# A change to a kernel

A Trainium2 kernel in raw Bass. Each change is traced through the code before it is run; then its result is given, and at the end why.

## The inputs

From the reference program:

~~~python
kernel_name = 'mk_xattn_seq_d4_seqx_r4_a7e5f8'
~~~

The reference program's inputs, by name, type and shape:

~~~text
x: float32 [16, 128, 256]
ctx_1024: float32 [16, 128, 256]
itok_BxS2_4_31999: int32 [16, 128]
ctxb_2048x64: float32 [16, 128, 64]
mask_BxSxS2_fk0: float32 [16, 128, 128]
L0_xattn_Wq: float32 [256, 256]
L0_xattn_bq: float32 [256]
L0_xattn_Wk: float32 [256, 256]
L0_xattn_bk: float32 [256]
L0_xattn_Wv: float32 [256, 256]
L0_xattn_bv: float32 [256]
L0_xattn_Wo: float32 [256, 256]
L0_xattn_bo: float32 [256]
L0_xattn_Wg: float32 [256, 256]
L0_xattn_bg: float32 [256]
L0_xattn_W1: float32 [1024, 256]
L0_xattn_b1: float32 [1024]
L0_xattn_W2: float32 [256, 1024]
L0_xattn_b2: float32 [256]
L0_xattn_g1: float32 [256]
L0_xattn_be1: float32 [256]
L0_xattn_g2: float32 [256]
L0_xattn_be2: float32 [256]
L1_xattn_norm1_w: float32 [256]
L1_xattn_norm1_b: float32 [256]
L1_xattn_norm2_w: float32 [256]
L1_xattn_norm2_b: float32 [256]
L1_xattn_norm3_w: float32 [256]
L1_xattn_norm3_b: float32 [256]
L1_xattn_gamma1: float32 [256]
L1_xattn_gamma2: float32 [256]
L1_xattn_fc1_w: float32 [4, 256]
L1_xattn_fc1_b: float32 [4]
L1_xattn_fc2_w: float32 [256, 4]
L1_xattn_fc2_b: float32 [256]
L2_xattn_Wq: float32 [256, 256]
L2_xattn_bq: float32 [256]
L2_xattn_Wk: float32 [256, 256]
L2_xattn_bk: float32 [256]
L2_xattn_Wv: float32 [256, 256]
L2_xattn_bv: float32 [256]
L2_xattn_W1: float32 [1024, 256]
L2_xattn_b1: float32 [1024]
L2_xattn_W2: float32 [256, 1024]
L2_xattn_b2: float32 [256]
L2_xattn_ln_g: float32 [256]
L2_xattn_ln_b: float32 [256]
L3_xattn_A: float32 [64, 64]
L3_xattn_Bmat: float32 [256, 64]
L3_xattn_Cmat: float32 [64, 256]
L3_xattn_W_in: float32 [256, 256]
L3_xattn_b_in: float32 [256]
L3_xattn_W_qkv: float32 [768, 256]
L3_xattn_b_qkv: float32 [768]
L3_xattn_W_o: float32 [256, 256]
L3_xattn_b_o: float32 [256]
L3_xattn_W_prog: float32 [256, 64]
L3_xattn_b_prog: float32 [256]
L3_xattn_g1: float32 [256]
L3_xattn_beta1: float32 [256]
L3_xattn_g2: float32 [256]
L3_xattn_beta2: float32 [256]
~~~

## The kernel

This version passes the check below. Parts that the changes do not touch are left out, as marked.

~~~python
from contextlib import ExitStack
import concourse.bass as bass
from concourse import mybir
ALU = mybir.AluOpType
ACT = mybir.ActivationFunctionType
AX = mybir.AxisListType
F32 = mybir.dt.float32
P = 128
B = 16
D = 256
DC = D // P
FF = 1024
FC = FF // P
PAIR = 2
NT = B // PAIR
PT = PAIR * P
SS = 64
PP = 64
EPS = 1e-5
NEG = -1e9
COLS = {}
_at = 0
# ... lines 23 to 29 left out
NCOL = _at
ROWS = {n: k for k, n in enumerate(["bo_bg", "L0_b2", "n2w", "n2b_all", "gamma2", "n3w", "L2_g", "L2_b_b2", "L3_bo",
                                    "b_prog", "bg", "gamma1", "n3b", "L2_b2"])}
KEPT = 10
TENSOR_ORDER = """
# ... lines 35 to 80 left out
VECTOR_ORDER = """
# ... lines 82 to 154 left out
SCALAR_ORDER = """
# ... lines 156 to 179 left out
GPSIMD_ORDER = """
# ... lines 181 to 205 left out
LOAD_ORDER = """
# ... lines 207 to 209 left out
def parse(order):
    words = [word.split(".") for word in order.split()]
    return [(at[0], int(at[1:]), tuple(int(x) if x.isdigit() else x for x in step)) for at, *step in words]
PROGRAM = {"p": parse(TENSOR_ORDER), "d": parse(VECTOR_ORDER), "a": parse(SCALAR_ORDER), "g": parse(GPSIMD_ORDER)}
LOADS = [(at[0], int(at[1])) for at in (word.split(".") for word in LOAD_ORDER.split())]
def program(engine):
    return PROGRAM[engine]
def count(engine, *kinds):
    return {x: n + 1 for n, x in enumerate(x for x in program(engine) if x[2][0] in kinds)}
W_BANKS, S_BANKS = 4, 4
PROBS, TURNED, NORMED, MOMENTS = 6, 6, 3, 4
LAYER = {"A": "L0", "B": "L2", "C": "L3"}
KEYS = {"A": "H", "B": "J", "C": "K"}
QUERIES = {"A": "H", "B": "B", "C": "C"}
ROUNDS = [x for x in program("p") if x[2][0] == "score" and x[0] in LAYER]
FILLS = [x for x in program("p") if x not in set(ROUNDS)]
FILL_AT = {x: n for n, x in enumerate(FILLS)}
EMPTIED = {e: {x: n for n, x in enumerate(program(e)) if x in FILL_AT} for e in "da"}
ROUND_AT = {x: n for n, x in enumerate(ROUNDS)}
QUADS = [(s, i, 4 * (step[1] if len(step) > 1 else 0) + j) for s, i, step in ROUNDS for j in range(4)]
QUAD_AT = {x: n for n, x in enumerate(QUADS)}
MAXED, RSUMMED = count("d", "max"), count("d", "rec")
EXPED = {x: n + 1 for n, x in enumerate(x for x in program("a") if x[2][0] == "exp" and x[0] != "M")}
WEIGHED = count("g", "nrm")
STATED, NORM_AT = count("d", "stat"), count("d", "norm")
RSTD = count("g", "rstd")
JOBS = ("xb", "x2b", "x3b", "crg", "skip", "x5b", "x6b", "x7b")
SUMMED = count("g", *JOBS)
NORMS = [x for x in program("d") if x[2][0] == "norm"]
FIRST, SECOND = 64, 32
FIRST_FROM, SECOND_FROM = 67, 100
OCCUPIED = {("C", NT - 1, ("flip", "x6")): 14, ("C", NT - 1, ("q",)): 3, ("C", NT - 1, ("turn", 0)): 14,
# ... lines 242 to 244 left out
def network(nc, a, out):
    with ExitStack() as ctx:
        def sb(name, shape, dt=F32):
            return ctx.enter_context(nc.sbuf_tensor(name, shape, dt))
        def bank(name):
            return ctx.enter_context(nc.psum_tensor(name, [P, 512], F32))
        def sem(name):
            return ctx.enter_context(nc.semaphore(name))
        def weight(name, k, n):
            return sb(name, [P, k, n])
        wq = {l: weight(f"{l}_wq", DC, D) for l in ("L0", "L2", "L3")}
        wk = {l: weight(f"{l}_wk", DC, D) for l in ("L0", "L2", "L3")}
        wv = {l: weight(f"{l}_wv", DC, D) for l in ("L0", "L2", "L3")}
        wo = {l: weight(f"{l}_wo", DC, D) for l in ("L0", "L3")}
        wg = weight("L0_wg", DC, D)
        w1 = {l: weight(f"{l}_w1", DC, FF) for l in ("L0", "L2")}
        w2 = {l: weight(f"{l}_w2", FC, D) for l in ("L0", "L2")}
        fc1 = weight("L1_fc1", DC, 4)
        fc2 = sb("L1_fc2", [5, D])
        w_drive = weight("w_drive", DC, SS)
        b_drive = sb("b_drive", [SS, 1])
        bmat = weight("bmat", DC, SS)
        a_t = sb("a_t", [SS, SS])
        w_last = sb("w_last", [P, D])
        cols = sb("cols", [P, NCOL])
        fc1_b = sb("fc1_b", [4, 1])
        rows = sb("rows", [P, KEPT, D])
        ident = sb("ident", [P, P])
        masks = sb("masks", [P, 2])
        bk_half = sb("bk_half", [P, 2, 2, DC])
        bq_part = sb("bq_part", [P, 3, DC])
        causal = sb("causal", [P, P])
        half = sb("half", [P, PAIR])
        mean_w = sb("mean_w", [P, 1])
        means = sb("means", [P, B])
        zero = sb("zero", [SS, B])
        x_in = sb("x_in", [P, PAIR, D])
        c_in = sb("c_in", [P, PAIR, D])
        bias = sb("bias", [P, 2, PAIR, P])
        cT = sb("cT", [P, 2, DC, PT])
        n1T = sb("n1T", [P, DC, PT])
        n3T = sb("n3T", [P, 2, DC, PT])
        xn = sb("xn", [P, NORMED, PAIR, D])
        stats = sb("stats", [P, MOMENTS, PAIR, 6])
        moments = sb("moments", [P, MOMENTS, PAIR, 2])
        veps = sb("veps", [P, MOMENTS, PAIR])
        rstd = sb("rstd", [P, MOMENTS, PAIR])
        actT = {s: sb(f"{s}_actT", [P, DC, PT]) for s in "HAMBC"}
        qT = {s: sb(f"{s}_qT", [P, DC, PT]) for s in "ABC"}
        kT = {s: sb(f"{s}_kT", [P, DC, PAIR, 2, P]) for s in "AB"}
        k3T = sb("k3T", [P, DC, PT])
        vpad = {s: sb(f"{s}_vpad", [P, PAIR, 8, 48]) for s in "AB"}
        v3 = sb("v3", [P, PAIR, D])
        res = {s: sb(f"{s}_res", [P, PAIR, D]) for s in "AMBC"}
        cur = {s: sb(f"{s}_cur", [P, PAIR, D]) for s in "AB"}
        hidden = sb("hidden", [P, FC * PT])
        hT = hidden[:].rearrange("p (k t) -> p k t", k=FC)
        cr = sb("cr", [P, PAIR, D])
        crg = sb("crg", [P, PAIR, D])
        x4 = sb("x4", [P, 2, PAIR, D])
        v1 = sb("v1", [P, PAIR, 4])
        h4 = sb("h4", [5, PT])
        m_probs = sb("m_probs", [P, PAIR, P])
        m_probsT = sb("m_probsT", [P, PAIR, P])
        m_nmx, m_total, m_rtotal = sb("m_nmx", [P, PAIR]), sb("m_total", [P, PAIR]), sb("m_rtotal", [P, PAIR])
        probs = sb("probs", [P, PROBS * 4 * P])
        e_at = [probs[:, n * 4 * P:(n + 1) * 4 * P].rearrange("p (j k) -> p j k", j=4) for n in range(PROBS)]
        probsT = sb("probsT", [P, TURNED, 4, P])
        late = probsT[:, 0:2].rearrange("p r j k -> p (r j k)").rearrange("p (g d) -> p g d", g=4)
        nmx, total, rtotal = (sb(n, [P, PROBS, 4]) for n in ("nmx", "total", "rtotal"))
        x7_all = sb("x7_all", [P, B, D])
        u_all = sb("u_all", [SS, P, B])
        w_in = x7_all[:, B - DC:B, :]
        rows_apart = x7_all[:, 0:len(ROWS) - KEPT, :]
        w_state = probs[0:SS, 0:P * B].rearrange("p (t b) -> p t b", b=B)
        prog = x7_all[:, B // 2:B // 2 + 4, :].rearrange("p r d -> p (r d)").rearrange("p (b s) -> p b s", b=B)
        stT = hidden[:].rearrange("p (b t) -> p b t", b=B)
        s_bank = [bank(f"scores_bank_{n}") for n in range(S_BANKS)]
        w_bank = [bank(f"work_bank_{n}") for n in range(W_BANKS)]
        first_loaded, rows_loaded = sem("first_loaded"), sem("rows_loaded")
# ... lines 325 to 327 left out
        out_stored = sem("out_stored")
        set_up, set_up_dve, set_up_pe = sem("set_up"), sem("set_up_dve"), sem("set_up_pe")
        rows_ready = sem("rows_ready")
        filled = sem("filled")
# ... lines 332 to 340 left out
        def rows_over(name):
            return rows[:, ROWS[name]:ROWS[name] + 1, :].broadcast_to([P, PAIR, D])
        def row(name):
            n = ROWS[name]
            return rows[:, n, :] if n < KEPT else rows_apart[:, n - KEPT, :]
        def col(name, c):
            return cols[:, COLS[name] + c:COLS[name] + c + 1]
        def by_batch(d):
            return d[:].rearrange("p (b n) -> p b n", b=PAIR)
        def x7(i):
            return x7_all[:, PAIR * i:PAIR * i + PAIR, :]
        def bank_of(s, i, *step):
            return w_bank[FILL_AT[s, i, step] % W_BANKS]
        def filled_at(s, i, *step):
            return filled, FILL_AT[s, i, step] + 1
        def done(s, i, *step):
            if step == ("ct",):
                return ct_loaded[i % 2], 16 * (i // 2) + 16
            n = FILL_AT[s, i, step]
            return drained[n % W_BANKS], n // W_BANKS + 1
        def emptied_last(fills):
            out = []
            for e in "da":
                mine = [x for x in fills if x in EMPTIED[e]]
                if mine:
                    s, i, step = max(mine, key=EMPTIED[e].get)
                    out.append(done(s, i, *step))
            return out
        def done_sem(s, i, step):
            return drained[FILL_AT[s, i, step] % W_BANKS]
        def scored_at(s, i, q):
            return scored, QUAD_AT[s, i, q] // 4 + 1
        def normed_at(i, s, key, b=PAIR - 1):
            return normed, (NORM_AT[s, i, ("norm", key)] - 1) * PAIR + b + 1
        def summed_at(s, i, job):
            return summed, SUMMED[s, i, (job,)]
        def norm_slot(s, i, key):
            return xn[:, (NORM_AT[s, i, ("norm", key)] - 1) % NORMED]
        def stat_slot(s, i, key):
            return (STATED[s, i, ("stat", key)] - 1) % MOMENTS
        def quad_slot(s, i, q):
            return QUAD_AT[s, i, q] % PROBS
        def turn_slot(s, i, q):
            return probsT[:, QUAD_AT[s, i, q] % TURNED]
        def turn_before(s, i, q):
            n = QUAD_AT[s, i, q] - PROBS
            return QUADS[n] if n >= 0 else None
        def heads_of(s, q):
            if s == "C":
                return [(2 * b + c, b, c, None) for b in range(PAIR) for c in range(DC)]
            return [(2 * c + e, q // 4, c, e) for c in range(DC) for e in range(2)]
        FIRST_LOADS = [(ident[:], a["ident"]), (cols[:], a["cols"]), (masks[:], a["masks"]),
                       (wq["L0"][:], a["L0_wq"]), (wv["L0"][:], a["L0_wv"]), (wk["L0"][:], a["L0_wk"])]
        ROW_LOADS = [(rows[:].rearrange("p r d -> p (r d)"), a["rows"][:, 0:KEPT * D].broadcast_to([P, KEPT * D])),
                     (rows_apart.rearrange("p r d -> p (r d)"),
                      a["rows"][:, KEPT * D:len(ROWS) * D].broadcast_to([P, (len(ROWS) - KEPT) * D]))]
        L0_LOADS = [(fc1[:], a["L1_fc1"]), (fc1_b[:], a["fc1_b"]), (wo["L0"][:], a["L0_wo"]), (wg[:], a["L0_wg"]),
                    (w1["L0"][:], a["L0_w1"]), (w2["L0"][:], a["L0_w2"]),
                    (fc2[0:4, :], a["fc2"]), (fc2[4:5, :], a["fc2_b"])]
        REST_LOADS = [(w_in, a["L3_w_in"]), (bmat[:], a["L3_bmat"]), (causal[:], a["causal"]), (a_t[:], a["a_t"]),
                      (wk["L2"][:], a["L2_wk"]), (wv["L2"][:], a["L2_wv"]), (wk["L3"][:], a["L3_wk"]),
                      (wv["L3"][:], a["L3_wv"]),
                      (wq["L2"][:], a["L2_wq"]), (w1["L2"][:], a["L2_w1"]), (w2["L2"][:], a["L2_w2"]),
                      (wq["L3"][:], a["L3_wq"]), (wo["L3"][:], a["L3_wo"]), (w_last[0:SS, :], a["cmat"]),
                      (w_last[SS:P, :], a["wprog"]), (prog, a["prog"].rearrange("b s k -> s b k"))]
        block = ctx.enter_context(nc.Block())
        @block.sync
        def _(sp):
            def load_x(i):
                sp.dma_start(x_in[:], a["x"][bass.ds(i * PAIR, PAIR)].rearrange("b s d -> s b d"))\
                    .then_inc(x_loaded, 16)
            def load_c(i):
                sp.dma_start(c_in[:], a["ctx"][bass.ds(i * PAIR, PAIR)].rearrange("b s d -> s b d"))\
                    .then_inc(c_loaded, 16)
            def load_ct(i):
                sp.dma_start(cT[:, i % 2].rearrange("p c (b t) -> p (c b) t", b=PAIR), a["ctxT"][i])\
                    .then_inc(ct_loaded[i % 2], 16)
            def load_mask(i):
                sp.dma_start(bias[:, i % 2], a["mask"][bass.ds(i * PAIR, PAIR)].rearrange("b q k -> q b k"))\
                    .then_inc(mask_loaded, 16)
            load_x(0)
# ... lines 422 to 426 left out
            for t, src in ROW_LOADS:
                sp.dma_start(t, src).then_inc(rows_loaded, 16)
            for t, src in L0_LOADS:
                sp.dma_start(t, src).then_inc(l0_loaded, 16)
            for t, src in REST_LOADS:
# ... lines 432 to 455 left out
            for n in range(2 * NT):
                sp.wait_ge(last_added, n + 1)
                i, of = n % NT, slice(0, FIRST) if n < NT else slice(FIRST, FIRST + SECOND)
                sp.dma_start(out[bass.ds(i * PAIR, PAIR), of].rearrange("b s d -> s b d"), x7(i)[of]).then_inc(out_stored, 16)
            for j in (0, 1):
                sp.wait_ge(late_added, 2)
# ... lines 462 to 465 left out
        def _(pe):
            waited = {}
            def ready(of, n):
                if waited.get(of.name, 0) < n:
                    waited[of.name] = n
                    pe.wait_ge(of, n)
            def open_bank(s, i, step):
                n = FILL_AT[s, i, step]
                if n >= W_BANKS:
                    ready(drained[n % W_BANKS], n // W_BANKS)
                return w_bank[n % W_BANKS]
            def occupy(d, n, columns=P):
                for _ in range(n):
                    nc.tensor.matmul(d[0:32, 0:columns], wq["L0"][:, 0, 0:32], wk["L0"][:, 0, 0:columns], start=True,
                                     stop=True, skip_group_check=True)
# ... lines 481 to 502 left out
            def project(s, i, step, w, xT, m0=0):
                d = open_bank(s, i, step)
                for m in range(2):
                    for k in range(DC):
                        mm = nc.tensor.matmul(d[:, m * PT:m * PT + PT], w[:, k, (m0 + m) * P:(m0 + m) * P + P],
                                              xT[:, k, :], start=(k == 0), stop=(k == DC - 1))
                mm.then_inc(filled, 1)
            def project_rows(s, i, step, *terms):
                d = open_bank(s, i, step)
                for b in range(PAIR):
                    todo = [(xT[:, k, b * P:b * P + P], w[:, k, :]) for xT, w in terms for k in range(w.shape[1])]
                    for n, (xT, w) in enumerate(todo):
                        mm = nc.tensor.matmul(d[:, b * D:b * D + D], xT, w, start=(n == 0), stop=(n == len(todo) - 1))
                mm.then_inc(filled, 1)
            def scores(s, i, step):
# ... lines 518 to 535 left out
                                mm = nc.tensor.matmul(s_bank[g][:, at:at + P], qT["C"][of, c, b * P:b * P + P],
                                                      k3T[of, c, b * P:b * P + P], start=True, stop=True)
                else:
                    b = step[1]
                    for c in range(DC):
                        for g in range(4):
                            of = slice(32 * g, 32 * g + 32)
                            mm = nc.tensor.matmul(s_bank[g][:, c * 2 * P:(c + 1) * 2 * P],
                                                  qT[s][of, c, b * P:b * P + P],
                                                  kT[s][of, c, b].rearrange("p e t -> p (e t)"), start=True, stop=True)
                mm.then_inc(scored, 1)
            def mix(s, i, step):
# ... lines 548 to 553 left out
                for n in range(4):
                    for g in range(4):
                        j, b, c, e = tiles[g][n]
                        pT = turn_slot(s, i, first + g)[:, j, :]
                        if s == "C":
                            values = v3[:, b, (4 * c + g) * 32:(4 * c + g) * 32 + 32]
                            dst = d[32 * g:32 * g + 32, c * PT + b * P:c * PT + b * P + P]
                        else:
                            values = vpad[s][:, b, 4 * c + g, 16 * e:16 * e + 32]
                            dst = d[32 * g:32 * g + 32, c * P:c * P + P]
                        mm = nc.tensor.matmul(dst, values, pT, start=(e != 1), stop=(e != 0))
                mm.then_inc(filled, 1)
            pe.wait_ge(first_loaded, 16 * len(FIRST_LOADS))
            loaded = {"l0": False, "rest": False}
            def need(what):
                if not loaded[what]:
                    loaded[what] = True
                    if what == "l0":
                        pe.wait_ge(l0_loaded, 16 * len(L0_LOADS))
                    else:
                        pe.wait_ge(rest_loaded, 16 * len(REST_LOADS))
            def drive_weight():
                need("rest")
                d = s_bank[0]
                for m in range(DC):
                    for k in range(DC):
                        nc.tensor.matmul(d[:, m * SS:m * SS + SS], w_in[:, k, m * P:m * P + P], bmat[:, k, :],
                                         start=(k == 0), stop=(k == DC - 1))
                for k in range(DC):
                    mm = nc.tensor.matmul(d[0:SS, 128:129], bmat[:, k, :], col("L3_bin", k),
                                          start=(k == 0), stop=(k == DC - 1))
                for b in range(B):
                    mm = nc.tensor.matmul(d[SS:P, 2 * P + b:2 * P + b + 1], prog[:, b, :], mean_w[:], start=True, stop=True)
                mm.then_inc(set_up_pe, 1)
            for s, i, step in program("p"):
                kind, key = step[0], step[1] if len(step) > 1 else None
                if s in "JBKC":
                    need("rest")
                if (s, i, step) in OCCUPIED:
                    occupy(open_bank(s, i, step), OCCUPIED[s, i, step])
                if kind == "flip":
                    flip(s, i, step)
                elif kind == "q":
                    ready(*done(s, i, "flip", {"H": "x", "B": "x4", "C": "x6"}[s]))
                    project(s, i, step, wq[{"H": "L0", "B": "L2", "C": "L3"}[s]], actT[s])
                elif kind == "k":
                    ready(*done(*{"H": ("H", i, "flip", "x"), "J": ("G", i, "ct"),
                                       "K": ("G", i, "flip", "cn")}[s]))
                    project(s, i, step, wk[{"H": "L0", "J": "L2", "K": "L3"}[s]],
                            {"H": actT["H"], "J": cT[:, i % 2], "K": n3T[:, i % 2]}[s])
                elif kind == "v":
                    ready(*done(*{"H": ("H", i, "flip", "x"), "J": ("G", i, "ct"),
                                       "K": ("G", i, "flip", "cn")}[s]))
                    project_rows(s, i, step, ({"H": actT["H"], "J": cT[:, i % 2], "K": n3T[:, i % 2]}[s],
                                              wv[{"H": "L0", "J": "L2", "K": "L3"}[s]]))
                elif kind == "v1":
                    need("l0")
                    ready(*done("G", i, "flip", "cn"))
                    d = open_bank(s, i, step)
                    for b in range(PAIR):
                        for k in range(DC):
                            mm = nc.tensor.matmul(d[:, 4 * b:4 * b + 4], n1T[:, k, b * P:b * P + P], fc1[:, k, :],
                                                  start=(k == 0), stop=(k == DC - 1))
                    mm.then_inc(filled, 1)
                elif kind == "score" and s in LAYER:
                    if (s, i) == ("B", 0) and key == 0:
                        t, j, before = ROUNDS[ROUND_AT[s, i, step] - 1]
                        ready(maxed, MAXED[t, j, ("max", 4 * before[1] + 3)])
                        drive_weight()
                        pe.wait_ge(set_up_dve, 2)
                    scores(s, i, step)
                elif kind == "score":
# ... lines 626 to 628 left out
                    else:
                        ready(*done("M", i, "flip", "cr"))
                    keysT = n1T if key == "a" else actT["M"]
                    d = open_bank(s, i, step)
                    for b in range(PAIR):
                        for k in range(DC):
                            mm = nc.tensor.matmul(d[:, b * P:b * P + P], actT["M"][:, k, b * P:b * P + P],
                                                  keysT[:, k, b * P:b * P + P], start=(k == 0), stop=(k == DC - 1))
                    mm.then_inc(filled, 1)
                elif kind == "turn":
                    ready(weighed, WEIGHED[s, i, ("nrm", key)])
                    d = open_bank(s, i, step)
                    src = m_probs if s == "M" else e_at[quad_slot(s, i, key)]
                    for j in range(PAIR if s == "M" else 4):
                        mm = nc.tensor.transpose(d[:, j * P:j * P + P], src[:, j, :], ident[:])
                    mm.then_inc(filled, 1)
                elif kind == "mix" and s == "M":
                    ready(*done("M", i, "turn", "a"))
                    ready(*done("G", i, "v1"))
                    d = open_bank(s, i, step)
                    for b in range(PAIR):
                        mm = nc.tensor.matmul(d[0:4, b * P:b * P + P], v1[:, b, :], m_probsT[:, b, :],
                                              start=True, stop=True)
                    mm.then_inc(filled, 1)
                elif kind == "mix":
                    mix(s, i, step)
                elif kind == "out":
                    if s == "A":
                        need("l0")
                        for at in emptied_last([("A", i, ("mix", b)) for b in range(PAIR)]):
                            ready(*at)
                        ready(*done("G", i, "ct"))
                        project_rows(s, i, step, (qT["A"], wo["L0"]), (cT[:, i % 2], wg))
                    else:
                        ready(*done("C", i, "mix"))
                        project_rows(s, i, step, (qT["C"], wo["L3"]))
                elif kind == "ffn1":
                    need("l0")
                    ready(*done(s, i, "flip", {"A": "x2", "B": "x5"}[s]))
                    project(s, i, step, w1[LAYER[s]], actT[s], 2 * key)
                elif kind == "ffn2":
                    for at in emptied_last([(s, i, ("ffn1", m)) for m in range(FC // 2)]):
                        ready(*at)
                    project_rows(s, i, step, (hT, w2[LAYER[s]]))
                elif kind == "cross":
                    ready(*done("M", i, "mix", "a"))
                    d = open_bank(s, i, step)
                    for b in range(PAIR):
                        mm = nc.tensor.matmul(d[:, b * D:b * D + D], h4[:, b * P:b * P + P], fc2[:],
                                              start=True, stop=True)
                    mm.then_inc(filled, 1)
                elif kind == "self":
                    ready(*done("M", i, "turn", "s"))
                    ready(*summed_at("M", i, "crg"))
                    d = open_bank(s, i, step)
                    for b in range(PAIR):
                        mm = nc.tensor.matmul(d[:, b * D:b * D + D], m_probsT[:, b, :], crg[:, b, :],
                                              start=True, stop=True)
                    mm.then_inc(filled, 1)
                elif kind == "drive":
                    ready(*done("C", i, "flip", "x7"))
                    d = open_bank(s, i, step)
                    for k in range(DC):
                        mm = nc.tensor.matmul(d[0:SS, 0:PT], w_drive[:, k, :], actT["C"][:, k, :],
                                              start=(k == 0), stop=(k == DC - 1))
                    mm.then_inc(filled, 1)
            def from_u(n):
                lo = 32 * n - 1 if n else 0
                dst = s_bank[n][0:SS, 0:512] if n else s_bank[n][0:SS, B:512]
                return nc.tensor.matmul(dst, a_t[:], u_all[:, lo:32 * n + 31, :], start=True, stop=(n == 0),
                                        skip_group_check=True)
            def last_part(k):
                n, b, lo = k // 4, k // 2 % B, (k % 2) * P
                of = slice(0, FIRST) if n < NT else slice(FIRST, FIRST + SECOND)
                if k % 4 == 0:
                    if n % NT == 0:
                        pe.wait_ge(states_ready, 2 + n // NT)
# ... lines 706 to 709 left out
                at = (b % PAIR) * D + lo
                mm = nc.tensor.matmul(w_bank[n % W_BANKS][of, at:at + P], stT[:, b, of], w_last[:, lo:lo + P],
                                      start=True, stop=True)
                if k % 4 == 3:
                    mm.then_inc(last_filled, 1)
            ready(exped, EXPED["C", NT - 1, ("exp", 3)])
            occupy(s_bank[3], 4)
            pe.wait_ge(*done("C", NT - 1, "drive"))
            mm = from_u(0)
            part = 0
            for t in range(1, P):
                if t > 1:
                    pe.wait_ge(silued, t - 1)
                    mm = nc.tensor.matmul(s_bank[t // 32][0:SS, (t % 32) * B:(t % 32) * B + B], a_t[:],
                                          w_state[:, t - 1, :], start=False, stop=True, skip_group_check=True)
                mm.then_inc(stepped, 1)
                if t in (8, 40, 72):
                    from_u(t // 32 + 1)
                elif t < FIRST_FROM:
                    occupy(s_bank[3], 1, P + 16)
                if t >= (FIRST_FROM if part < 2 * B else SECOND_FROM) and t != 72:
                    last_part(part)
                    part += 1
            pe.wait_ge(states_ready, 5)
            for g in range(4):
                for j in range(4):
                    mm = nc.tensor.matmul(s_bank[g // 2][32 * j:32 * j + 32, (g % 2) * D:(g % 2) * D + D],
                                          stT[:, 4 * g + j, FIRST + SECOND:P], w_last[:], start=True, stop=True)
                if g % 2:
# ... lines 739 to 742 left out
        def _(pool):
            nc.gpsimd.memset(half[:], -0.5)
            nc.gpsimd.memset(zero[:], 0.0)
            nc.gpsimd.memset(mean_w[:], 1.0 / P)
            nc.gpsimd.memset(h4[:], 1.0).then_inc(set_up, 1)
            nc.gpsimd.memset(vpad["A"][:], 0.0).then_inc(set_up, 1)
            nc.gpsimd.memset(vpad["B"][:], 0.0).then_inc(set_up, 1)
            def add(out, a0, a1, op=ALU.add):
                return nc.gpsimd.tensor_tensor(out, a0, a1, op)
            def combine_rows():
                pool.wait_ge(rows_loaded, 16 * len(ROW_LOADS))
                add(row("bo_bg"), row("bo_bg"), row("bg"))
                add(row("L2_b_b2"), row("L2_b_b2"), row("L2_b2"))
                add(row("gamma1"), row("gamma1"), row("gamma2"), ALU.mult).then_inc(rows_ready, 1)
                pool.wait_ge(rows_ready, 1)
                add(row("n3w"), row("n3w"), row("gamma1"), ALU.mult)
                add(row("n3b"), row("n3b"), row("gamma1"), ALU.mult).then_inc(rows_ready, 1)
                pool.wait_ge(rows_ready, 2)
                add(row("n2b_all"), row("n2b_all"), row("n3b")).then_inc(rows_ready, 1)
                pool.wait_ge(rows_ready, 3)
            links = 0
            def link(ins, links):
                ins.then_inc(pool_link, 1)
                pool.wait_ge(pool_link, links)
# ... lines 767 to 819 left out
        def _(dve):
            def norm_io(s, i, key):
                return {"x": (x_in[:], None), "c": (c_in[:], None), "x2": (cur["A"][:], ("A", i, "out")),
                        "x3": (cur["A"][:], ("A", i, "ffn2")), "cr": (cr[:], ("M", i, "cross")),
                        "x5": (cur["B"][:], ("B", i, "flip", "o")), "x6": (cur["B"][:], ("B", i, "ffn2")),
                        "x7": (x7(i), ("C", i, "out"))}[key]
            def link(ins, links):
                ins.then_inc(dve_link, 1)
                dve.wait_ge(dve_link, links)
# ... lines 829 to 835 left out
            for l, name in enumerate(("L0_bk", "L2_bk")):
                for h in range(2):
                    ins = nc.vector.tensor_scalar(bk_half[:, l, h, :], cols[:, COLS[name]:COLS[name] + DC],
                                                  masks[:, h:h + 1], None, ALU.mult)
            ins.then_inc(set_up_dve, 1)
            dve.wait_ge(set_up_dve, 1)
            dve.wait_ge(set_up, 3)
            def maximum(s, i, q):
                slot = quad_slot(s, i, q)
                dve.wait_ge(*scored_at(s, i, q))
                before = turn_before(s, i, q)
                if before:
                    t, j, of = before
                    dve.wait_ge(*filled_at(t, j, "turn", of))
                d = s_bank[q % 4]
                if s == "C":
                    return nc.vector.tensor_reduce(nmx[:, slot, :], d[:].rearrange("p (j k) -> p j k", j=4),
                                                   AX.X, ALU.max, negate=True)
                if s == "A" and q == 0:
                    dve.wait_ge(biased, i + 1)
                dve.sem_inc(dve_waited, 1)
                for j in range(4):
                    more = bias[:, i % 2, q // 4, :] if s == "A" else causal[:]
                    ins = nc.vector.tensor_tensor_reduce(out=e_at[slot][:, j, :], in0=d[:, j * P:j * P + P], in1=more,
                                                         scale=-1.0, scalar=3.0e38, op0=ALU.add, op1=ALU.min,
                                                         accum_out=nmx[:, slot, j:j + 1])
                return ins
# ... lines 863 to 877 left out
            for s, i, step in program("d"):
# ... lines 879 to 883 left out
                if kind == "stat":
# ... lines 885 to 900 left out
                    link(ins, links)
                    nc.vector.tensor_scalar(veps[:, n, :], moments[:, n, :, 1], EPS, None, ALU.add).then_inc(stated, 1)
                elif kind == "norm":
                    normalise(s, i, key)
                elif kind == "bias":
                    dve.wait_ge(mask_loaded, i * 16 + 16)
                    nc.vector.tensor_scalar(bias[:, i % 2], bias[:, i % 2], 1.0, -NEG, ALU.subtract, ALU.mult)\
                        .then_inc(biased, 1)
                elif kind == "flip" and key == "o":
                    if i:
                        dve.wait_ge(*summed_at("C", i - 1, "x6b"))
                    nc.vector.tensor_tensor(cur["B"][:], by_batch(d), x4[:, i % 2], ALU.add).then_inc(free, 1)
                elif kind == "flip":
                    g, b = {"x": ("L0_g1", "L0_be1"), "x2": ("L0_g2", "L0_be2"), "x3": ("L1_n2w", "L1_n2b"),
                            "cr": ("L1_n3w", "L1_n3b"), "x5": ("L2_g", "L2_b"), "x6": ("L3_g1", "L3_be1"),
                            "x7": ("L3_g2", "L3_be2")}[key]
                    for c in range(DC):
                        ins = nc.vector.tensor_scalar(actT[s][:, c, :], d[:, c * PT:c * PT + PT], col(g, c), col(b, c),
                                                      ALU.mult, ALU.add)
                    ins.then_inc(free, 1)
                elif kind == "v":
                    heads = d[:].rearrange("p (b h e n) -> p b h e n", b=PAIR, h=8, e=2)
                    to = vpad[{"H": "A", "J": "B"}[s]]
                    for e, lo in ((0, 0), (1, 32)):
                        for b in range(PAIR):
                            ins = nc.vector.tensor_copy(to[:, b, :, lo:lo + 16], heads[:, b, :, e, :])
                    ins.then_inc(free, 1)
                elif kind == "max" and s == "M":
                    dve.wait_ge(*filled_at("M", i, "score", key))
                    d = bank_of("M", i, "score", key)
                    nc.vector.tensor_reduce(m_nmx[:], d[:, 0:PT].rearrange("p (j k) -> p j k", j=PAIR),
                                            AX.X, ALU.max, negate=True).then_inc(maxed, 1)
                elif kind == "max":
                    if (s, i, key) == ("B", 0, 0):
                        dve.wait_ge(set_up_pe, 1)
                        nc.vector.tensor_copy(w_drive[:], s_bank[0][:, 0:DC * SS].rearrange("p (m s) -> p m s", m=DC))
                        nc.vector.tensor_copy(means[SS:P, :], s_bank[0][SS:P, 2 * P:2 * P + B])
                        nc.vector.tensor_copy(b_drive[:], s_bank[0][0:SS, 128:129]).then_inc(set_up_dve, 1)
                    maximum(s, i, key).then_inc(maxed, 1)
                elif kind == "rec":
                    if s == "M":
                        dve.wait_ge(*done("M", i, "score", key))
                    else:
                        dve.wait_ge(exped, EXPED[s, i, ("exp", key)])
                    if s == "M":
                        ins = nc.vector.reciprocal(m_rtotal[:], m_total[:])
                    else:
                        n = quad_slot(s, i, key)
                        ins = nc.vector.reciprocal(rtotal[:, n, :], total[:, n, :])
                    ins.then_inc(rsummed, 1)
                elif kind == "turn" and s == "M":
                    nc.vector.tensor_copy(m_probsT[:], d[:, 0:PT].rearrange("p (j k) -> p j k", j=PAIR))\
                        .then_inc(free, 1)
                elif kind == "turn":
                    n = QUAD_AT[s, i, key]
# ... lines 956 to 958 left out
                    nc.vector.tensor_copy(turn_slot(s, i, key), d[:].rearrange("p (j k) -> p j k", j=4))\
                        .then_inc(free, 1)
                elif kind == "mix":
                    at = COLS[f"{LAYER[s]}_bv"]
                    if s == "C":
                        bv = cols[:, at:at + DC].unsqueeze(2).broadcast_to([P, DC, PT])
                        ins = nc.vector.tensor_tensor(qT["C"][:], d[:].rearrange("p (c t) -> p c t", c=DC), bv, ALU.add)
                    else:
                        bv = cols[:, at:at + DC].unsqueeze(2).broadcast_to([P, DC, P])
                        ins = nc.vector.tensor_tensor(qT[s][:, :, key * P:key * P + P],
                                                      d[:, 0:DC * P].rearrange("p (c t) -> p c t", c=DC), bv, ALU.add)
                    ins.then_inc(free, 1)
                elif kind in ("out", "ffn2"):
                    job, to, more = {("out", "A"): ("xb", cur["A"][:], res["A"]),
# ... lines 973 to 975 left out
                    dve.wait_ge(*summed_at(s, i, job))
                    nc.vector.tensor_tensor(to, by_batch(d), more[:], ALU.add).then_inc(free, 1)
                elif kind == "ffn1":
                    for m in range(2):
                        k = 2 * key + m
                        ins = nc.vector.tensor_scalar(hT[:, k, :], d[:, m * PT:m * PT + PT], col("L0_b1", k),
                                                      0.0, ALU.add, ALU.max)
                    ins.then_inc(free, 1)
                elif kind == "self":
                    dve.wait_ge(*summed_at("M", i, "skip"))
                    nc.vector.tensor_tensor(x4[:, i % 2], by_batch(d), res["M"][:], ALU.add).then_inc(free, 1)
                elif kind == "drive":
                    nc.vector.tensor_scalar(u_all[:, :, bass.ds(i * PAIR, PAIR)],
                                            d[0:SS, 0:PT].rearrange("p (b t) -> p t b", b=PAIR), b_drive[:], None,
                                            ALU.add).then_inc(free, 1)
            dve.wait_ge(*filled_at("B", NT - 1, "ffn2"))
            nc.vector.tensor_copy(stT[SS:P, :, :], means[SS:P, :].unsqueeze(2).broadcast_to([SS, B, P]))
            def states(t0, t1):
                dve.wait_ge(silued, max(t1 - 1, 1))
                nc.vector.tensor_tensor(stT[0:SS, :, t0:t1], w_state[:, t0:t1, :].rearrange("p t b -> p b t"),
                                        u_all[:, t0:t1, :].rearrange("p t b -> p b t"), ALU.add).then_inc(states_ready, 1)
            def add_last(n):
                dve.wait_ge(last_filled, n + 1)
                if n == 0:
                    dve.wait_ge(*summed_at("C", NT - 1, "x7b"))
                of = slice(0, FIRST) if n < NT else slice(FIRST, FIRST + SECOND)
                nc.vector.tensor_tensor(x7(n % NT)[of], by_batch(w_bank[n % W_BANKS])[of], x7(n % NT)[of], ALU.add)\
                    .then_inc(last_added, 1)
            def add_late(k):
                dve.wait_ge(late_filled, k + 1)
                if k == 0:
                    dve.wait_ge(late_moved, 16 * 4)
                nc.vector.tensor_tensor(late[:, 2 * k:2 * k + 2, :], by_batch(s_bank[k]), late[:, 2 * k:2 * k + 2, :],
                                        ALU.add).then_inc(late_added, 1)
            states(0, 32)
# ... lines 1011 to 1025 left out
        def _(act):
            act.wait_ge(first_loaded, 16 * len(FIRST_LOADS))
            act.wait_ge(set_up_dve, 1)
            act.wait_ge(set_up, 3)
            for s, i, step in program("a"):
                kind, key = step[0], step[1] if len(step) > 1 else None
                if (s, i, step) in FILL_AT:
                    act.wait_ge(*filled_at(s, i, *step))
                    d = bank_of(s, i, *step)
                    free = done_sem(s, i, step)
                if kind == "exp" and s == "M":
                    act.wait_ge(maxed, MAXED["M", i, ("max", key)])
                    d = bank_of("M", i, "score", key)
                    for j in range(PAIR):
                        ins = nc.scalar.activation(m_probs[:, j, :], d[:, j * P:j * P + P], ACT.Exp,
                                                   bias=m_nmx[:, j:j + 1], scale=1.0, accum_out=m_total[:, j:j + 1])
                    ins.then_inc(done_sem("M", i, ("score", key)), 1)
                elif kind == "exp":
                    act.wait_ge(maxed, MAXED[s, i, ("max", key)])
                    slot = quad_slot(s, i, key)
                    for j in range(4):
                        src = s_bank[key % 4][:, j * P:j * P + P] if s == "C" else e_at[slot][:, j, :]
                        ins = nc.scalar.activation(e_at[slot][:, j, :], src, ACT.Exp, bias=nmx[:, slot, j:j + 1],
                                                   scale=1.0 if s == "C" else -1.0, accum_out=total[:, slot, j:j + 1])
                    ins.then_inc(exped, 1)
                elif kind == "mix":
                    nc.scalar.activation(h4[0:4, :], d[0:4, 0:PT], ACT.Gelu, bias=fc1_b[:]).then_inc(free, 1)
                elif kind == "flip" and key == "x4":
                    nc.scalar.copy(actT["B"][:], d[:].rearrange("p (c t) -> p c t", c=DC))\
                        .then_inc(free, 1)
                elif kind == "flip" and key == "cn":
                    for dst, g, b in ((n1T[:], "L1_n1w", "L1_n1b"), (n3T[:, i % 2], "L3_g1", "L3_be1")):
                        for c in range(DC):
                            ins = nc.scalar.activation(dst[:, c, :], d[:, c * PT:c * PT + PT], ACT.Identity,
                                                       bias=col(b, c), scale=col(g, c))
                    ins.then_inc(free, 1)
                elif kind == "q":
                    l, to, by = {"H": (0, qT["A"], 0.25), "B": (1, qT["B"], 0.25), "C": (2, qT["C"], 32 ** -0.5)}[s]
                    for c in range(DC):
                        ins = nc.scalar.activation(to[:, c, :], d[:, c * PT:c * PT + PT], ACT.Identity,
                                                   bias=bq_part[:, l, c:c + 1], scale=by)
                    ins.then_inc(free, 1)
                elif kind == "k" and s == "K":
                    for c in range(DC):
                        ins = nc.scalar.activation(k3T[:, c, :], d[:, c * PT:c * PT + PT], ACT.Identity,
                                                   bias=col("L3_bk", c))
                    ins.then_inc(free, 1)
                elif kind == "k":
                    l, to = {"H": (0, kT["A"]), "J": (1, kT["B"])}[s]
                    for c in range(DC):
                        for e in range(2):
                            ins = nc.scalar.activation(to[:, c, :, e, :],
                                                       d[:, c * PT:c * PT + PT].rearrange("p (b t) -> p b t", b=PAIR),
                                                       ACT.Identity, bias=bk_half[:, l, e, c:c + 1],
                                                       scale=masks[:, e:e + 1])
                    ins.then_inc(free, 1)
                elif kind == "v1":
                    nc.scalar.copy(v1[:], d[:, 0:4 * PAIR].rearrange("p (b n) -> p b n", b=PAIR)).then_inc(free, 1)
                elif kind == "v":
                    nc.scalar.copy(v3[:], by_batch(d)).then_inc(free, 1)
                elif kind == "turn":
                    n = QUAD_AT[s, i, key]
                    if n >= TURNED:
                        t, j, before = QUADS[n - TURNED]
                        act.wait_ge(*filled_at(t, j, "mix", *(() if t == "C" else (before // 4,))))
                    nc.scalar.copy(turn_slot(s, i, key), d[:].rearrange("p (j k) -> p j k", j=4)).then_inc(free, 1)
                elif kind == "cross":
                    nc.scalar.copy(cr[:], by_batch(d)).then_inc(free, 1)
                elif kind == "ffn1" and s == "A":
                    for m in range(2):
                        k = 2 * key + m
                        ins = nc.scalar.activation(hT[:, k, :], d[:, m * PT:m * PT + PT], ACT.Relu,
                                                   bias=col("L0_b1", k))
                    ins.then_inc(free, 1)
                elif kind == "ffn1":
                    for m in range(2):
                        k = 2 * key + m
                        ins = nc.scalar.activation(hT[:, k, :], d[:, m * PT:m * PT + PT], ACT.Gelu,
                                                   bias=col("L2_b1", k))
                    ins.then_inc(free, 1)
            act.wait_ge(*filled_at("C", NT - 1, "out"))
            nc.scalar.activation(w_state[:, 0, :], zero[:], ACT.Silu)
# ... lines 1108 to 1132 left out
    def lhs(w):
        return np.ascontiguousarray(w.T.reshape(-1, P, w.shape[0]).transpose(1, 0, 2))
    def rhs(w):
        return np.ascontiguousarray(w.reshape(-1, P, w.shape[1]).transpose(1, 0, 2))
# ... lines 1137 to 1164 left out
def kernel(**inputs):
    import numpy as _np
    import concourse.bacc as _bacc
    from concourse.bass_utils import run_bass_kernel_spmd as _run
    nc = _bacc.Bacc("TRN2", target_bir_lowering=False, num_devices=1)
    arrays = {f"in_{k}": v for k, v in _arrays(inputs).items()}
    a = {k[3:]: nc.dram_tensor(k, v.shape, mybir.dt.from_np(v.dtype), kind="ExternalInput").ap()
         for k, v in arrays.items()}
    out = nc.dram_tensor("out_0", (B, P, D), F32, kind="ExternalOutput").ap()
    network(nc, a, out)
    r = _run(nc, [arrays], core_ids=[0])
    return r.results[0]["out_0"]
~~~

## The check

Each version is built for the chip and then run in the instruction-level simulator with its race detector on. The run must end, and the outputs must be finite and agree with the reference within bounds. A version can fail by a data race, a semaphore race, a deadlock, NaN or inf, wrong values, a read of memory that it has not written, or a refusal by the build. The simulator fills memory that was never written with NaN and refuses most reads of bytes that still belong to an earlier tile.

## Change 1, to the kernel above

~~~diff
--- before.py
+++ after.py
@@ -260,14 +260,14 @@
         w1 = {l: weight(f"{l}_w1", DC, FF) for l in ("L0", "L2")}
         w2 = {l: weight(f"{l}_w2", FC, D) for l in ("L0", "L2")}
         fc1 = weight("L1_fc1", DC, 4)
-        fc2 = sb("L1_fc2", [5, D])
+        fc2 = sb("L1_fc2", [32 + 5, D])
         w_drive = weight("w_drive", DC, SS)
-        b_drive = sb("b_drive", [SS, 1])
+        b_drive = sb("b_drive", [P, 1])
         bmat = weight("bmat", DC, SS)
         a_t = sb("a_t", [SS, SS])
         w_last = sb("w_last", [P, D])
         cols = sb("cols", [P, NCOL])
-        fc1_b = sb("fc1_b", [4, 1])
+        fc1_b = sb("fc1_b", [32 + 4, 1])
         rows = sb("rows", [P, KEPT, D])
         ident = sb("ident", [P, P])
         masks = sb("masks", [P, 2])
@@ -303,7 +303,7 @@
         crg = sb("crg", [P, PAIR, D])
         x4 = sb("x4", [P, 2, PAIR, D])
         v1 = sb("v1", [P, PAIR, 4])
-        h4 = sb("h4", [5, PT])
+        h4 = sb("h4", [32 + 5, P])
         m_probs = sb("m_probs", [P, PAIR, P])
         m_probsT = sb("m_probsT", [P, PAIR, P])
         m_nmx, m_total, m_rtotal = sb("m_nmx", [P, PAIR]), sb("m_total", [P, PAIR]), sb("m_rtotal", [P, PAIR])
@@ -394,9 +394,10 @@
         ROW_LOADS = [(rows[:].rearrange("p r d -> p (r d)"), a["rows"][:, 0:KEPT * D].broadcast_to([P, KEPT * D])),
                      (rows_apart.rearrange("p r d -> p (r d)"),
                       a["rows"][:, KEPT * D:len(ROWS) * D].broadcast_to([P, (len(ROWS) - KEPT) * D]))]
-        L0_LOADS = [(fc1[:], a["L1_fc1"]), (fc1_b[:], a["fc1_b"]), (wo["L0"][:], a["L0_wo"]), (wg[:], a["L0_wg"]),
+        L0_LOADS = [(fc1[:], a["L1_fc1"]), (fc1_b[0:4, :], a["fc1_b"]), (fc1_b[32:36, :], a["fc1_b"]), (wo["L0"][:], a["L0_wo"]), (wg[:], a["L0_wg"]),
                     (w1["L0"][:], a["L0_w1"]), (w2["L0"][:], a["L0_w2"]),
-                    (fc2[0:4, :], a["fc2"]), (fc2[4:5, :], a["fc2_b"])]
+                    (fc2[0:4, :], a["fc2"]), (fc2[4:5, :], a["fc2_b"]), (fc2[32:36, :], a["fc2"]),
+                    (fc2[36:37, :], a["fc2_b"])]
         REST_LOADS = [(w_in, a["L3_w_in"]), (bmat[:], a["L3_bmat"]), (causal[:], a["causal"]), (a_t[:], a["a_t"]),
                       (wk["L2"][:], a["L2_wk"]), (wv["L2"][:], a["L2_wv"]), (wk["L3"][:], a["L3_wk"]),
                       (wv["L3"][:], a["L3_wv"]),
@@ -580,8 +581,9 @@
                         nc.tensor.matmul(d[:, m * SS:m * SS + SS], w_in[:, k, m * P:m * P + P], bmat[:, k, :],
                                          start=(k == 0), stop=(k == DC - 1))
                 for k in range(DC):
-                    mm = nc.tensor.matmul(d[0:SS, 128:129], bmat[:, k, :], col("L3_bin", k),
-                                          start=(k == 0), stop=(k == DC - 1))
+                    for b in range(PAIR):
+                        mm = nc.tensor.matmul(d[SS * b:SS * b + SS, 128:129], bmat[:, k, :], col("L3_bin", k),
+                                              start=(k == 0), stop=(k == DC - 1))
                 for b in range(B):
                     mm = nc.tensor.matmul(d[SS:P, 2 * P + b:2 * P + b + 1], prog[:, b, :], mean_w[:], start=True, stop=True)
                 mm.then_inc(set_up_pe, 1)
@@ -647,7 +649,7 @@
                     ready(*done("G", i, "v1"))
                     d = open_bank(s, i, step)
                     for b in range(PAIR):
-                        mm = nc.tensor.matmul(d[0:4, b * P:b * P + P], v1[:, b, :], m_probsT[:, b, :],
+                        mm = nc.tensor.matmul(d[32 * b:32 * b + 4, 0:P], v1[:, b, :], m_probsT[:, b, :],
                                               start=True, stop=True)
                     mm.then_inc(filled, 1)
                 elif kind == "mix":
@@ -674,7 +676,8 @@
                     ready(*done("M", i, "mix", "a"))
                     d = open_bank(s, i, step)
                     for b in range(PAIR):
-                        mm = nc.tensor.matmul(d[:, b * D:b * D + D], h4[:, b * P:b * P + P], fc2[:],
+                        of = slice(32 * b, 32 * b + 5)
+                        mm = nc.tensor.matmul(d[:, b * D:b * D + D], h4[of, :], fc2[of, :],
                                               start=True, stop=True)
                     mm.then_inc(filled, 1)
                 elif kind == "self":
@@ -689,8 +692,9 @@
                     ready(*done("C", i, "flip", "x7"))
                     d = open_bank(s, i, step)
                     for k in range(DC):
-                        mm = nc.tensor.matmul(d[0:SS, 0:PT], w_drive[:, k, :], actT["C"][:, k, :],
-                                              start=(k == 0), stop=(k == DC - 1))
+                        for b in range(PAIR):
+                            mm = nc.tensor.matmul(d[SS * b:SS * b + SS, 0:P], w_drive[:, k, :],
+                                                  actT["C"][:, k, b * P:b * P + P], start=(k == 0), stop=(k == DC - 1))
                     mm.then_inc(filled, 1)
             def from_u(n):
                 lo = 32 * n - 1 if n else 0
@@ -935,7 +939,7 @@
                         dve.wait_ge(set_up_pe, 1)
                         nc.vector.tensor_copy(w_drive[:], s_bank[0][:, 0:DC * SS].rearrange("p (m s) -> p m s", m=DC))
                         nc.vector.tensor_copy(means[SS:P, :], s_bank[0][SS:P, 2 * P:2 * P + B])
-                        nc.vector.tensor_copy(b_drive[:], s_bank[0][0:SS, 128:129]).then_inc(set_up_dve, 1)
+                        nc.vector.tensor_copy(b_drive[:], s_bank[0][:, 128:129]).then_inc(set_up_dve, 1)
                     maximum(s, i, key).then_inc(maxed, 1)
                 elif kind == "rec":
                     if s == "M":
@@ -985,9 +989,10 @@
                     dve.wait_ge(*summed_at("M", i, "skip"))
                     nc.vector.tensor_tensor(x4[:, i % 2], by_batch(d), res["M"][:], ALU.add).then_inc(free, 1)
                 elif kind == "drive":
-                    nc.vector.tensor_scalar(u_all[:, :, bass.ds(i * PAIR, PAIR)],
-                                            d[0:SS, 0:PT].rearrange("p (b t) -> p t b", b=PAIR), b_drive[:], None,
-                                            ALU.add).then_inc(free, 1)
+                    for b in range(PAIR):
+                        of = slice(SS * b, SS * b + SS)
+                        ins = nc.vector.tensor_scalar(u_all[:, :, i * PAIR + b], d[of, 0:P], b_drive[of, :], None, ALU.add)
+                    ins.then_inc(free, 1)
             dve.wait_ge(*filled_at("B", NT - 1, "ffn2"))
             nc.vector.tensor_copy(stT[SS:P, :, :], means[SS:P, :].unsqueeze(2).broadcast_to([SS, B, P]))
             def states(t0, t1):
@@ -1049,7 +1054,10 @@
                                                    scale=1.0 if s == "C" else -1.0, accum_out=total[:, slot, j:j + 1])
                     ins.then_inc(exped, 1)
                 elif kind == "mix":
-                    nc.scalar.activation(h4[0:4, :], d[0:4, 0:PT], ACT.Gelu, bias=fc1_b[:]).then_inc(free, 1)
+                    for b in range(PAIR):
+                        of = slice(32 * b, 32 * b + 4)
+                        ins = nc.scalar.activation(h4[of, :], d[of, 0:P], ACT.Gelu, bias=fc1_b[of, :])
+                    ins.then_inc(free, 1)
                 elif kind == "flip" and key == "x4":
                     nc.scalar.copy(actT["B"][:], d[:].rearrange("p (c t) -> p c t", c=DC))\
                         .then_inc(free, 1)
~~~

### Trace

1. The diff, hunk by hunk.
 - Allocations: `fc2` goes from 5 to 37 partitions, `b_drive` from 64 to 128, `fc1_b` from 4 to 36. `h4` becomes `[37, P]`.
 - `L0_LOADS`: adds `fc1_b[32:36]`, `fc2[32:36]`, `fc2[36:37]`.
 - `drive_weight`: the bias product goes to `s_bank[0]` partitions 0-63 and 64-127, column 128.
 - M `mix`: batch b goes to `d[32*b:32*b+4, 0:P]`.
 - `cross`: batch b reads `h4` and `fc2` at partitions 32b..32b+4 and writes `d[:, b*D:b*D+D]`.
 - `drive` on the tensor queue: batch b goes to partitions 64b..64b+63, columns 0:128.
 - Vector: `b_drive` copies 128 partitions, and `drive` becomes two `tensor_scalar`.
 - Scalar: the Gelu becomes two activations, at partitions 0-3 and 32-35.

2. Space. Free bytes per partition stay the same for `fc2` (1024), `b_drive` (4) and `fc1_b` (4). `h4` falls from 1024 to 512. Nothing grows.

3. Are the new load targets written before use? `fc1_b[0:4]` and `fc1_b[32:36]` each receive the four rows of `a["fc1_b"]`. `fc2` gets rows 0-3, 4, 32-35 and 36. Rows 5-31 are never written, but `h4[of, :]` and `fc2[of, :]` cover only 0-4 and 32-36. Each load shown in the loop does `.then_inc(l0_loaded, 16)`, and the tensor queue waits on `16 * len(L0_LOADS)`. The list grows from 8 to 11 entries and the wait from 128 to 176, so it still needs every load.

4. Does the Gelu see `fc1_b`? The scalar queue waits on `filled_at("M", i, "mix", "a")`. The tensor queue reaches that mix after `ready(*done("G", i, "v1"))`, and `v1` begins with `need("l0")`. That closes the bias read.

5. Does `h4` hold its ones row? `nc.gpsimd.memset(h4[:], 1.0)` covers partitions 0-36, and scalar waits `set_up, 3` before its first step. The activations overwrite rows 0-3 and 32-35, leaving rows 4 and 36 at 1.0. The bias row of `fc2` sits at 4 and 36, so both products are affine as before.

6. M `mix` into one bank. For b=0 the output is partitions 0-3, for b=1 it is 32-35; both contract over all 128 partitions. These are column tiles 0 and 32. The second `start=True` clears bits in quadrant 1 only. The Trainium skill's PSUM page lets different column tiles write disjoint partitions of the same bank at the same time. The scalar reads `d[of, 0:P]` are exactly the written bytes, and `.then_inc(free, 1)` on the second activation follows the first on a strict FIFO. No fault here.

7. `drive` flags. The order is k=0 b=0, k=0 b=1, k=1 b=0, k=1 b=1, with `start` at k=0. Could b=1's start clear b=0's partial sum? b=0 owns quadrants 0-1 and b=1 owns quadrants 2-3; the zero region is bank × written quadrants, so the clear stays apart. The row span is all 128 rows in both. Sums are right.

8. `drive_weight`. Column 128 is outside the weight columns 0-127 and outside the means columns 256-271. The two interleaved groups again occupy separate quadrant pairs. The later `prog` matmuls start in quadrants 2-3, clearing bits but not data, and column 128 is already complete. `set_up_pe` rises on the last matmul, and Vector waits for it before `b_drive[:]` reads all 128 rows, which are all written.

9. Vector `drive`. For b=1 the input is `d[64:128, 0:P]`, the scalar is `b_drive[64:128, :]`, and the output is `u_all[:, :, i*PAIR+1]` on partitions 0-63. There are 64 lanes on each side and shapes `[64,128]` throughout. The PSUM input and SBUF scalar start together; a shifted output start is described as a held case, not as illegal. There is only one SBUF input, so the two-input quadrant hang does not arise. For i=0 the columns are 0 and 1, for i=3 they are 6 and 7, for i=7 they are 14 and 15. All 16 are covered. The semaphore is on the second instruction.

10. `cross`, bank and rows. `h4[of, :]` with b=0 starts at partition 0 with K=5: a row tile at row 0. With b=1 it starts at 32: a row tile at row 32. Both have M=128, so both write partitions 0-127, all four quadrants. Destinations are columns 0-255 and 256-511 of the same `w_bank[n % W_BANKS]`, one 2 KiB bank. Before the change both matmuls used row group 0.

11. Does anything order the two? `ready(*done("M", i, "mix", "a"))` and `open_bank` both precede the loop. Between b=0 and b=1 there is no wait, and only the last matmul does `mm.then_inc(filled, 1)`. Queue order remains. The tensor-engine page says MATMULs start and end in program order but that those in different row groups overlap, with starts about 4 ns apart. With N=256, both are streaming together.

12. Is overlap in that bank allowed, since the columns differ? The PSUM page says different row tiles may not access the same bank at the same time, and that software must synchronize them. It measures two TensorE writes from different row tiles of one tiling mode into one bank × quadrant as `PSUM_COLLISION` at four or more fp32 columns. Disjoint columns do not exempt them, since the rule goes by bank × quadrant. The printed `scores` branch, by comparison, uses row slices `32 * g` with `s_bank[g]`, one bank per row tile. `cross` has no such separation.

13. Other row tiles near it: M `mix`, `drive` and `project` contract over all 128 partitions, so no second such pair arises in the new code. `h4` reuse: the next M mix completes after the earlier `cross` on the tensor queue, and scalar waits for its `filled`, so the rewrite is ordered.

14. Left out here are `_arrays`, `flip`, `last_part` and parts of `mix` and `scores`; none alters the printed `cross` loop. The arithmetic of the change holds. The expected first failure is the unordered pair of row-tile writes in `cross` of pair 0, repeated for every i. The remaining doubt is whether the detector marks two matmuls of one queue as a bank conflict; if it does not, the values should agree.

Verdict before the run: it passes the check (chance of passing: 27 in 100).

### Result

The version failed with a data race.

~~~text
PsumBankConflict: PSUM bank conflict (core 0): PE WRITE(work_bank_0) and the earlier PE WRITE(work_bank_0) both use PSUM bank 4, partitions 0-31, and nothing orders them: the earlier instruction is PE instruction #305 and engine PE is only synchronized with PE instructions through #296. PSUM collision: two Tensor Engine matmuls from different row tiles (stationary operands at SBUF partitions 0 and 32, tiling mode 32x128) write the same PSUM bank quadrant (partitions 0-127 and 0-127) without ordering. The PE array runs different row tiles of one tiling mode concurrently; on trn2 this is NRT error 1004 (PSUM_COLLISION) at 4 or more fp32 columns per matmul and silently wrong sums at 1-2 columns.
Prior Instruction I-596 :  PE Matmult wait:S[drained_0]>=13 out=[dt.float32@work_bank_0_set:[[512, 128], [1, 256]]] in=[dt.float32@L1_fc2_set:[[256, 5], [1, 256]], dt.float32@h4_set:[[128, 5], [1, 128]]] start_tensor_calc=True stop_tensor_calc=True tile_size=(32, 128) tile_position=(0, 0) 
Current Instruction I-597 :  PE Matmult out=[dt.float32@work_bank_0_set+256:[[512, 128], [1, 256]]] in=[dt.float32@L1_fc2_set+8192:[[256, 5], [1, 256]], dt.float32@h4_set+4096:[[128, 5], [1, 128]]] start_tensor_calc=True stop_tensor_calc=True tile_size=(32, 128) tile_position=(32, 0)  update:S[filled]++1
~~~

## Trying a fix

Steps 10 to 12 found it: I-596 and I-597 are the `cross` matmuls at row tiles 0 and 32, both into `work_bank_0`, PSUM bank 4. A repair must complete I-596 before I-597; a semaphore wait keeps the split and the bank rotation.

~~~diff
--- before.py
+++ after.py
@@ -328,5 +328,5 @@
         out_stored = sem("out_stored")
         set_up, set_up_dve, set_up_pe = sem("set_up"), sem("set_up_dve"), sem("set_up_pe")
-        rows_ready = sem("rows_ready")
+        rows_ready, cross_half = sem("rows_ready"), sem("cross_half")
         filled = sem("filled")
         drained = [sem(f"drained_{n}") for n in range(W_BANKS)]
@@ -677,4 +677,7 @@
                     d = open_bank(s, i, step)
                     for b in range(PAIR):
+                        if b:
+                            mm.then_inc(cross_half, 1)
+                            ready(cross_half, waited.get(cross_half.name, 0) + 1)
                         of = slice(32 * b, 32 * b + 5)
                         mm = nc.tensor.matmul(d[:, b * D:b * D + D], h4[of, :], fc2[of, :],
~~~

The first matmul raises `cross_half` on completion, and the tensor queue waits for exactly that count before the second, so the two row tiles cannot overlap. The increment precedes its wait on one queue, so no deadlock arises, and `filled` keeps its counts. One more semaphore is used. The run stopped before the split `drive` was proven; its quadrants and partition shift look sound, which leaves only a modest doubt. Chance of passing: 87 in 100.

The patched version passed the check.

The run confirms that the wait on `cross_half` orders the two `cross` writes and that the split `drive` passes in the same version; the patched version was not run on a chip. The patch cures the fault and keeps every line of the change. It gives up the overlap of the two `cross` halves. The sentence before the patch, "A repair must complete I-596 before I-597", is too narrow: giving each half its own bank would also keep the row tiles apart, though no run tried it.

## Why change 1 failed

The deciding rule is in the Trainium skill's PSUM page: different row tiles of one tiling mode must not write one bank × quadrant at the same time, and software has to order them. Before the change `h4` and `fc2` started at partition 0 for both batches, so the two matmuls shared a row tile and queue order was enough. A chip would be harmed too: the page measures a collision error for writes this wide.

The trace in hindsight. The verdict line, "it passes the check", was wrong, and it contradicts both its own chance of 27 in 100 and step 14, which expects a failure. Steps 10 to 12 name the exact pair and rule. Step 14 left doubt over "whether the detector marks two matmuls of one queue as a bank conflict". The message settles that it does, and the page cited in step 12 already leaves the ordering of different row tiles to software, although all TensorE writes share one queue.

Step 13 goes beyond the printed code: "the next M mix completes after the earlier `cross` on the tensor queue" depends on `TENSOR_ORDER`, which is left out. Step 14 says "pair 0", which is likely, but neither the message nor the printed order names the pair. Its list of what is left out is also wrong: `last_part` is printed but for four lines, and the order lists, which are left out, are missing from it.

Step 9 misreads the Vector page where it says "a shifted output start is described as a held case": the held model compares an output's start quadrant with that of the last output into the same memory, not with the instruction's own input. The trace named no second fault, and none showed. The split `drive` and `drive_weight` products that steps 7 to 9 cleared remain in the patched version.

To carry over. When a change moves small-contraction matmul operands to another start partition such as 32, check whether matmuls of different row tiles now write the same PSUM bank and quadrants with no wait between them. Disjoint columns and queue order do not protect them where they share one tiling mode.
